# A change to a kernel

A Trainium2 kernel in Tile. Each change is traced through the code before it is run; then its result is given, and at the end why.

## The inputs

The reference program's inputs, by name, type and shape:

~~~text
x: float32 [2, 1024, 256]
ctx_1024: float32 [2, 77, 256]
mask_BxS2_bf1: bool [2, 77]
mask_Bx1x1xS2_ik0: int32 [2, 1, 1, 77]
L0_attn_Wq: float32 [256, 256]
L0_attn_Wk: float32 [256, 256]
L0_attn_Wv: float32 [256, 256]
L0_attn_Wo: float32 [256, 256]
L0_attn_W_down_kv: float32 [256, 64]
L0_attn_W_up_k: float32 [64, 256]
L0_attn_W_up_v: float32 [64, 256]
L0_xattn_Wq: float32 [256, 256]
L0_xattn_bq: float32 [256]
L0_xattn_Wk: float32 [256, 256]
L0_xattn_bk: float32 [256]
L0_xattn_Wv: float32 [256, 256]
L0_xattn_bv: float32 [256]
L0_xattn_Wo: float32 [256, 256]
L0_xattn_bo: float32 [256]
L0_ffn_w1: float32 [1024, 256]
L0_ffn_b1: float32 [1024]
L0_ffn_w2: float32 [256, 1024]
L0_ffn_b2: float32 [256]
L1_attn_Wq: float32 [256, 256]
L1_attn_bq: float32 [256]
L1_attn_Wk: float32 [256, 256]
L1_attn_bk: float32 [256]
L1_attn_Wv: float32 [256, 256]
L1_attn_bv: float32 [256]
L1_attn_Wo: float32 [256, 256]
L1_attn_bo: float32 [256]
L1_attn_random_matrix: float32 [16, 64]
L1_xattn_Wq: float32 [256, 256]
L1_xattn_bq: float32 [256]
L1_xattn_Wk: float32 [256, 256]
L1_xattn_bk: float32 [256]
L1_xattn_Wv: float32 [256, 256]
L1_xattn_bv: float32 [256]
L1_xattn_Wo: float32 [256, 256]
L1_xattn_bo: float32 [256]
L1_ffn_Wg: float32 [256, 8]
L1_ffn_bg: float32 [8]
L1_ffn_W1: float32 [8, 256, 1024]
L1_ffn_b1: float32 [8, 1024]
L1_ffn_W2: float32 [8, 1024, 256]
L1_ffn_b2: float32 [8, 256]
~~~

## The kernel

This version passes the check below. Parts that the changes do not touch are left out, as marked.

~~~python
from contextlib import ExitStack
import concourse.bass as bass
import concourse.tile as tile
from concourse import mybir
from concourse.masks import make_identity
from concourse._compat import with_exitstack
F32 = mybir.dt.float32
F32R = mybir.dt.float32r
BF16 = mybir.dt.bfloat16
U8 = mybir.dt.uint8
I32 = mybir.dt.int32
AF = mybir.ActivationFunctionType
# ... lines 13 to 15 left out
P = 128
B, S, D = 2, 1024, 256
H, HD = 16, 16
# ... lines 19 to 21 left out
NM = 64
KC = D // P
TPB = S // P
NT = B * TPB
BLK = 512
TPN = BLK // P
NBLK = S // BLK
NSLOT = 2 * NT + NE - 1
NG = 4
GP = 4
HA = HD + 1
VW = H * HA + 15
CLAMP = 10000.0
SAFE = 1000.0
MAGIC = 12582912.0
LN_EPS = 1e-5
C_BQ0, C_BK0, C_BQ1, C_BK1 = 0, 4, 8, 12
C_ABQ, C_ABK = 16, 18
C_B1 = 20
C_SEL = C_B1 + NE * (FF // P)
C_ROW = C_SEL + 1
C_HEAD = C_ROW + 1
NCOL = C_HEAD + 8
R_BV0, R_BO0, R_FB1, R_FB2 = 0, 256, 512, 1536
R_ABV, R_ABO, R_BV1, R_BO1, R_BG = 1792, 2048, 2304, 2560, 2816
NROW = 2824
@with_exitstack
def decoder_kernel(ctx: ExitStack, tc: tile.TileContext, a: dict, out: bass.AP):
    nc = tc.nc
    const = ctx.enter_context(tc.tile_pool(name="const", bufs=1))
    xpool = ctx.enter_context(tc.tile_pool(name="x", bufs=1))
    small = ctx.enter_context(tc.tile_pool(name="small", bufs=4))
    act = ctx.enter_context(tc.tile_pool(name="act", bufs=2))
    dram = ctx.enter_context(tc.tile_pool(name="dram", bufs=1, space=bass.MemoryType.DRAM))
    xn_rows = dram.tile([NT * P, D], F32, tag="xn_rows", name="xn_rows")
    def big():
        return ps_big.tile([P, 2, 512], F32, tag="big", name="big")
    def mm():
        return ps_mm.tile([P, 512], F32, tag="mm", name="mm")
    def tp():
        return ps_tp.tile([P, 512], F32, tag="tp", name="tp")
    xs = [xpool.tile([P, D], F32, tag=f"x{t}", name=f"x{t}") for t in range(NT)]
# ... lines 64 to 75 stand in the diff
        return (
            load_w(pool, f"x{l}_wq", NG * P),
            load_w(pool, f"x{l}_wk", NG * P),
            load_w(pool, f"x{l}_wv", D),
            load_w(pool, f"x{l}_wo", D),
        )
    ident = const.tile([P, P], F32, tag="ident", name="ident")
    make_identity(nc, ident)
    ident_h = const.tile([P, P], BF16, tag="ident_h", name="ident_h")
    nc.vector.tensor_copy(ident_h, ident)
    ones = const.tile([P, P], F32, tag="ones", name="ones")
    nc.gpsimd.memset(ones, 1.0)
    eps = const.tile([P, 1], F32, tag="eps", name="eps")
    nc.gpsimd.memset(eps, LN_EPS)
    def layernorm(b, put):
        mv = small.tile([P, TPB, 2], F32, tag="mv", name="mv")
        for i in range(TPB):
            st = small.tile([P, 6], F32, tag="st", name="st")
            nc.vector.bn_stats(st, xs[b * TPB + i])
            nc.vector.bn_aggr(mv[:, i, :], st)
        rstd = small.tile([P, TPB], F32, tag="rstd", name="rstd")
        nc.scalar.activation(rstd, mv[:, :, 1], AF.Sqrt, bias=eps)
        nc.vector.reciprocal(rstd, rstd)
        for i in range(TPB):
            xn = act.tile([P, D], F32, tag="xn", name="xn")
            nc.vector.tensor_scalar(
                xn, xs[b * TPB + i], mv[:, i, 0:1], rstd[:, i : i + 1], ALU.subtract, ALU.mult
            )
            put(i, xn)
    def layernorm_T(b, pool, tag):
        blocks = [pool.tile([P, KC, BLK], F32, tag=tag, name=tag) for _ in range(NBLK)]
        def put(i, xn):
# ... lines 108 to 110 left out
            n, j = divmod(i, TPN)
            nc.any.tensor_copy(
                blocks[n][:, :, j * P : (j + 1) * P],
                pt[:, : KC * P].rearrange("p (c t) -> p c t", c=KC),
            )
        layernorm(b, put)
        return blocks
    def add_row(t, off):
        nc.gpsimd.tensor_tensor(xs[t], xs[t], rows[:, off : off + D], ALU.add)
    def project_out(t, o, w):
        pt = tp()
        for c in range(KC):
            nc.tensor.transpose(pt[:, c * P : (c + 1) * P], o[:, c * P : (c + 1) * P], ident)
        oT = act.tile([P, KC, P], F32, tag="oT", name="oT")
        nc.any.tensor_copy(oT, pt[:, : KC * P].rearrange("p (c t) -> p c t", c=KC))
        pm = mm()
        for c in range(KC):
            nc.tensor.matmul(
                pm[:, :D], lhsT=oT[:, c, :], rhs=w[:, c, :], start=(c == 0), stop=(c == KC - 1)
            )
        nc.vector.tensor_tensor(xs[t], xs[t], pm[:, :D], ALU.add)
    def softmax_out(t, pv, w):
        pv3 = pv[:, : H * HA].rearrange("p (h e) -> p h e", e=HA)
        rden = small.tile([P, H, 1], F32, tag="rden", name="rden")
        nc.vector.reciprocal(rden, pv3[:, :, HD:HA])
        o = act.tile([P, H, HD], F32, tag="o", name="o")
        nc.vector.tensor_tensor(o, pv3[:, :, :HD], rden.to_broadcast([P, H, HD]), ALU.mult)
        project_out(t, o.rearrange("p h e -> p (h e)"), w)
    flag_t = const.tile([1, 1], I32, tag="flag_t", name="flag_t")
    with ExitStack() as ph:
# ... lines 141 to 154 stand in the diff
        wq = load_w(wp, "a0_wq", D)
        cols = const.tile([P, NCOL], F32, tag="cols", name="cols")
        nc.sync.dma_start(out=cols, in_=a["cols"])
        load_x(1)
        wo = load_w(wp, "a0_wo", D)
        e = wp.tile([P, 2, S], F32, tag="e", name="e")
        e_i = tw.tile([P, S], I32, tag="yf", name="e_i", bufs=1)
        nc.gpsimd.iota(e_i, pattern=[[1, S]], base=0, channel_multiplier=0)
        nc.vector.tensor_copy(e[:, 0, :], e_i)
        nc.scalar.activation(e[:, 1, :], e[:, 0, :], AF.Exp, scale=0.01 * 0.01)
        nc.scalar.activation(e[:, 0, :], e[:, 0, :], AF.Exp, scale=-0.01 * 0.01)
        QR, KR = 3, 2
# ... lines 167 to 194 stand in the diff
        for m in range(KC):
            for c in range(KC):
                nc.tensor.matmul(
                    pm[:, m * NM : (m + 1) * NM], lhsT=wkT[:, c, m * P : (m + 1) * P],
                    rhs=wd[:, c, :], start=(c == 0), stop=(c == KC - 1),
# ... lines 200 to 211 stand in the diff
                    ALU.subtract, ALU.mult,
                )
                pt = psum()
                for c in range(KC):
                    nc.tensor.transpose(
# ... lines 217 to 230 stand in the diff
            def qk(which, m, n):
                ns = slice(n * BLK, (n + 1) * BLK)
                pm = psum()
                if which:
                    nc.tensor.matmul(
                        pm, lhsT=wuk[:, m * P : (m + 1) * P], rhs=latT[:, ns],
                        start=True, stop=True,
                    )
# ... lines 239 to 245 stand in the diff
                nc.vector.scalar_tensor_tensor(
                    yf, pm.unsqueeze(1).to_broadcast([P, 2, BLK]), 1.0 if which else 1.0 / 16.0,
                    e[:, :, ns], ALU.mult, ALU.mult,
                )
                nc.vector.tensor_reduce(
                    amax[:, which, b * KC + m, n : n + 1], pm, AX.X, ALU.max,
                    apply_absolute_value=True,
                )
                yh = tw.tile([P, 2, BLK], F32R, tag="yh", name="yh")
                nc.scalar.copy(yh, yf)
                yl = tw.tile([P, 2, BLK], F32R, tag="yl", name="yl", bufs=1)
                nc.gpsimd.tensor_tensor(yl, yf, yh.bitcast(F32), ALU.subtract)
# ... lines 258 to 264 stand in the diff
            def vals(i):
                pm = psum()
                nc.tensor.matmul(
                    pm[:, :D], lhsT=latT[:, i * P : (i + 1) * P], rhs=wuv, start=True, stop=True
                )
                nc.scalar.copy(
# ... lines 271 to 284 stand in the diff
            src = kd[b][4 * g : 4 * g + 4].rearrange("(a s) r n v t -> s r a n v t", s=2)
            for s in range(2):
                nc.sync.dma_start(out=t[64 * s : 64 * s + RK].bitcast(F32), in_=src[s])
        units = [(b, g, n) for b in range(B) for g in range(NG) for n in range(NBLK)]
        def load_q(u):
            b, g, n = units[u]
# ... lines 291 to 302 stand in the diff
            if (qt, p, s, half) == (0, 0, 0, 0):
                tops[u] = small.tile([P, TPN, 4, 2], F32, tag="tops", name="tops", bufs=2)
            pm = ps_x.tile([P, 512], F32, tag="x", name="x")
            cut = min(max((n * TPN + qt + 1) * P - half * 512, 0), 512)
            for v, lo, hi in ((LOWER, 0, cut), (UPPER, cut, 512)):
                if hi > lo:
                    q, k = stacks(u, p, s, v)
                    nc.tensor.matmul(
                        pm[:, lo:hi], lhsT=q[:, qt * P : (qt + 1) * P],
                        rhs=k[:, half, lo:hi], start=True, stop=True,
                    )
            nc.vector.tensor_reduce(
                tops[u][:, qt, 2 * p + s, half : half + 1], pm, AX.X, ALU.max
            )
        def max_end(u):
            top = tops.pop(u)
            mx = small.tile([P, TPN, 4, 1], F32, tag="mx", name="mx")
            nc.vector.tensor_reduce(mx, top, AX.X, ALU.max)
            pm = ps_m.tile([P, 512], F32, tag="m", name="m")
            for qt in range(TPN):
# ... lines 323 to 336 stand in the diff
        def exp_job(u, step, j):
            b, g, n = units[u]
            p, s = divmod(j, 2)
            ps = ps_e.tile([P, 2, 512], F32, tag="e", name="e")
            psf = ps.rearrange("p a b -> p (a b)")
            pt = ptp.tile([P, 1024], F32, tag="pT", name="pT")
            if step < 2:
                v = (UPPER, LOWER)[n]
                q, k = stacks(u, p, s, v)
                for i in range(2):
                    kt = (1 - n) * TPN + 2 * step + i
                    nc.tensor.matmul(
                        ps[:, i, :], lhsT=k[:, kt // TPN, kt % TPN * P : (kt % TPN + 1) * P], rhs=q,
                        start=True, stop=True,
                    )
                nc.scalar.activation(pt, psf, AF.Exp)
            else:
                tt = step - 2
                kt = n * TPN + tt
                cut = (tt + 1) * P
                q, k = stacks(u, p, s, UPPER)
                nc.tensor.matmul(
                    ps[:, 0, 512 - cut :], lhsT=k[:, n, tt * P : cut], rhs=q[:, :cut],
                    start=True, stop=True,
                )
                q, k = stacks(u, p, s, LOWER)
                nc.tensor.matmul(
                    ps[:, 1, : 640 - cut], lhsT=k[:, n, tt * P : cut],
# ... lines 365 to 374 left out
                    out=d, in_=d, pattern=[[1, P]], compare_op=ALU.is_ge, fill=0.0, base=0,
                    channel_multiplier=-1,
                )
            pts[u, step, j] = pt
        pvs = {}
        def pv_job(u, step, i):
            b, g, n = units[u]
            if (step, i) == (0, 0):
                pvs[u] = ps_v.tile([P, 512], F32, tag="pv", name="pv")
            pv = pvs[u]
            if step < 2:
                kt = (1 - n) * TPN + 2 * step + i
                src, dst = slice(i * 512, (i + 1) * 512), slice(0, 512)
            else:
                tt = step - 2
                kt = n * TPN + tt
                cut = (tt + 1) * P
                src, dst = ((slice(0, cut), slice(0, cut)),
                            (slice(cut, 640), slice(cut - P, 512)))[i]
            for j in range(4):
                h = 4 * g + j
                nc.tensor.matmul(
                    pv[32 * j : 32 * j + 32, dst],
                    lhsT=vas[b][:, kt, h * HA : h * HA + 32],
                    rhs=pts[u, step, j][:, src],
                    start=(step == 0 and i == 0),
                    stop=(step == STEPS - 1 and i == 1),
                )
# ... lines 403 to 409 stand in the diff
            outs[u] = oT
        def norm_job(u):
            b, g, n = units[u]
            oT = outs.pop(u)
            pm = ps_m.tile([P, 512], F32, tag="m", name="m")
            for qt in range(TPN):
                nc.tensor.transpose(
# ... lines 417 to 426 stand in the diff
                rden.to_broadcast([P, TPN, 4, HD]),
                ALU.mult,
# ... lines 429 to 435 stand in the diff
            nc.scalar.copy(oT, pm[:, : KC * P].rearrange("p (c t) -> p c t", c=KC))
            for c in range(KC):
                nc.tensor.matmul(
                    pm[:, D : 2 * D], lhsT=oT[:, c, :], rhs=wo[:, c, :],
                    start=(c == 0), stop=(c == KC - 1),
                )
            t = b * TPB + i
            nc.vector.tensor_tensor(xs[t], xs[t], pm[:, D : 2 * D], ALU.add)
        def stats(b):
            mv = lp.tile([P, TPB, 2], F32, tag=f"mv{b}", name=f"mv{b}")
            for i in range(TPB):
                st = small.tile([P, 6], F32, tag="st", name="st")
                nc.vector.bn_stats(st, xs[b * TPB + i])
                nc.vector.bn_aggr(mv[:, i, :], st)
            rstd = lp.tile([P, TPB], F32, tag=f"rs{b}", name=f"rs{b}")
            nc.scalar.activation(rstd, mv[:, :, 1], AF.Sqrt, bias=eps)
            nc.vector.reciprocal(rstd, rstd)
            return mv, rstd
        turn = [0]
        def psum_first():
            turn[0] += 1
            if turn[0] % 3 == 0:
                return ps_m.tile([P, 512], F32, tag="m", name="m")
            return ps_x.tile([P, 512], F32, tag="x", name="x")
# ... lines 460 to 467 stand in the diff
        load_q(0)
        load_q(1)
        st1 = stats(1)
        for job in jobs[NFIRST:]:
            job()
        MAXES = [
            (qt, p, s, half)
            for qt in range(TPN) for p in range(2) for half in range(2) for s in range(2)
        ]
        todo = []
        def maxima(k):
            for _ in range(k):
                if todo:
                    job = todo.pop(0)
                    job()
        def add_maxima(u):
            if u < len(units):
                todo.extend(lambda m=m: max_job(u, *m) for m in MAXES)
                todo.append(lambda: max_end(u))
        for u in range(2):
            add_maxima(u)
        maxima(len(MAXES) + 1)
        LEAD = 8
        maxima(LEAD)
        late = []
        pend = []
        for u in range(len(units) + 1):
            if u < len(units):
                b, g, n = units[u]
                if u + 2 < len(units):
                    load_q(u + 2)
                if n == 0 and u + 2 < len(units):
# ... lines 500 to 514 stand in the diff
                         lambda u=u, step=step: pv_job(u, step, 1)]
                    )
                    if step == 1 and u:
                        late.insert(0, lambda u=u: norm_job(u - 1))
                def last(u=u):
                    pv_job(u, STEPS - 1, 1)
                    evac_job(u)
                pend[-1] = last
                if (g, n) == (0, 0) and b:
                    late.extend(lambda i=i: proj_job(b - 1, i) for i in range(TPB))
            else:
                while pend:
                    pend.pop(0)()
                while late:
                    late.pop(0)()
                norm_job(u - 1)
                for i in range(TPB):
                    proj_job(B - 1, i)
        am = small.tile([P, 2, B * KC, 1], F32, tag="am", name="am")
        nc.vector.tensor_reduce(am, amax, AX.X, ALU.max)
        nc.vector.tensor_tensor(am[:, 0], am[:, 0], am[:, 1], ALU.mult)
        pm = ps_m.tile([P, 512], F32, tag="m", name="m")
        for c in range(B * KC):
            nc.tensor.matmul(
                pm[:1, 8 * c : 8 * c + 8], lhsT=am[:, 0, c, :], rhs=cols[:, C_HEAD : C_HEAD + 8],
                start=True, stop=True,
            )
        top = small.tile([1, 1], F32, tag="gtop", name="gtop")
        nc.vector.tensor_reduce(top, pm[:1, : 8 * B * KC], AX.X, ALU.max)
        nc.vector.tensor_scalar(top, top, 16.0 * SAFE, None, ALU.is_le)
        nc.vector.tensor_scalar(top, top, -1.0, 1.0, ALU.mult, ALU.add)
        nc.vector.tensor_copy(flag_t, top)
    ps_big = ctx.enter_context(tc.tile_pool(name="ps_big", bufs=2, space=PSUM))
    ps_tp = ctx.enter_context(tc.tile_pool(name="ps_tp", bufs=2, space=PSUM))
    ps_mm = ctx.enter_context(tc.tile_pool(name="ps_mm", bufs=2, space=PSUM))
    const2 = ctx.enter_context(tc.tile_pool(name="const2", bufs=1))
    rows = const2.tile([P, NROW], F32, tag="rows", name="rows")
    nc.sync.dma_start(out=rows, in_=a["rows"].to_broadcast([P, NROW]))
    ctxT = load_w(const2, "ctxT", B * SK)
    mask0 = const2.tile([P, B * SK], U8, tag="mask0", name="mask0")
    nc.sync.dma_start(out=mask0, in_=a["mask0"].to_broadcast([P, B * SK]))
    mask1 = const2.tile([P, B * SK], I32, tag="mask1", name="mask1")
    nc.sync.dma_start(out=mask1, in_=a["mask1"].to_broadcast([P, B * SK]))
    wg = load_w(const2, "m_wg", NE)
    mb2 = load_w(const2, "m_b2", D, rows=NE)
    x0_ctx = ctx.enter_context(ExitStack())
    x0p = x0_ctx.enter_context(tc.tile_pool(name="x0p", bufs=1, side="right"))
    x_w = [load_xw(x0p, 0)]
    def general_attention():
        with ExitStack() as ph:
            wp = ph.enter_context(tc.tile_pool(name="a0w", bufs=1))
            for b in range(B):
                load_x(b)
            wk = load_w(wp, "a0_wk", D)
            wv = load_w(wp, "a0_wv", D)
            wd = load_w(wp, "a0_wd", NM)
            wuk = load_w(wp, "a0_wuk32", NG * P, rows=NM)
            wuv = load_w(wp, "a0_wuv", D, rows=NM)
            wq = load_w(wp, "a0_wq32", NG * P)
            wo = load_w(wp, "a0_wo", D)
            BAND = S + S - P
            band_i = wp.tile([P, BAND], I32, tag="band_i", name="band_i")
            nc.gpsimd.iota(band_i, pattern=[[1, BAND]], base=-(S - P), channel_multiplier=-1)
            band = wp.tile([P, BAND], F32, tag="band", name="band")
# ... lines 579 to 581 left out
            kvp = ph.enter_context(tc.tile_pool(name="a0kv", bufs=1))
            qp = ph.enter_context(tc.tile_pool(name="a0q", bufs=2))
            sp = ph.enter_context(tc.tile_pool(name="a0s", bufs=3))
            ptp = ph.enter_context(tc.tile_pool(name="a0pt", bufs=2))
# ... lines 586 to 589 left out
            def a0_scores(qz, kT, i, h):
                g, j = divmod(h, GP)
# ... lines 592 to 600 left out
                s = sp.tile([P, S], F32, tag="s", name="s")
# ... lines 602 to 605 left out
                off = S - P - i * P
                nc.vector.tensor_tensor_reduce(
                    out=s,
                    in0=s,
                    in1=band[:, off : off + S],
# ... lines 611 to 620 left out
            def a0_values(s, va, pv, h):
                pT = ptp.tile([P, TPB, P], F32, tag="pT", name="pT")
                for half in range(2):
# ... lines 624 to 629 left out
                    nc.scalar.copy(
# ... lines 631 to 642 left out
            for k in range(2):
                qz = kvp.tile([P, NG, GP, QT * P], F32, tag=f"qz{k}", name=f"qz{k}")
                nc.gpsimd.memset(qz, 0.0)
                qzs.append(qz)
            def a0_queries(xT, k):
                n, j = divmod(k * QT, TPN)
                for g in range(NG):
                    pm = mm()
                    for c in range(KC):
                        nc.tensor.matmul(
                            pm[:, : QT * P],
                            lhsT=wq[:, c, g * P : (g + 1) * P],
                            rhs=xT[n][:, c, j * P : (j + QT) * P],
# ... lines 656 to 658 left out
                    for jj in range(GP):
                        r = slice(32 * jj, 32 * jj + 32)
# ... lines 661 to 663 left out
            for b in range(B):
                xT = layernorm_T(b, qp, "xT")
                kT = kvp.tile([P, NG, S], F32, tag="kT", name="kT")
                va = kvp.tile([P, TPB, H, HA], F32, tag="va", name="va")
                nc.gpsimd.memset(va[:, :, :, HD:HA], 1.0)
                for n in range(NBLK):
                    kvT = kvp.tile([P, KC, BLK], F32, tag="kvT", name="kvT")
                    for m in range(KC):
                        pm = mm()
                        for w_i, w in enumerate((wk, wv)):
                            for c in range(KC):
                                nc.tensor.matmul(
                                    pm,
                                    lhsT=w[:, c, m * P : (m + 1) * P],
                                    rhs=xT[n][:, c, :],
# ... lines 679 to 682 left out
                    latT = qp.tile([NM, BLK], F32, tag="latT", name="latT")
                    pm = mm()
                    for c in range(KC):
                        nc.tensor.matmul(
                            pm[:NM, :], lhsT=wd[:, c, :], rhs=kvT[:, c, :],
                            start=(c == 0), stop=(c == KC - 1),
                        )
                    nc.any.tensor_copy(latT, pm[:NM, :])
                    for g in range(NG):
# ... lines 692 to 695 left out
                        nc.any.tensor_copy(kT[:, g, n * BLK : (n + 1) * BLK], pm)
                    for j in range(TPN):
# ... lines 698 to 702 left out
                        nc.any.tensor_copy(
                            va[:, n * TPN + j, :, :HD],
                            pm[:, :D].rearrange("p (h e) -> p h e", e=HD),
                        )
                a0_queries(xT, 0)
                ahead = []
                units = [(i, h) for i in range(TPB) for h in range(H)]
                LOOK = 2
                pv = None
                for u in range(len(units) + LOOK):
                    if u < len(units):
                        i, h = units[u]
                        k = i // QT
                        if h == 0 and i % QT == 0 and (k + 1) * QT < TPB:
                            a0_queries(xT, k + 1)
                        ahead.append(a0_scores(qzs[k % 2], kT, i, h))
                    if u >= LOOK:
# ... lines 720 to 725 left out
                        if h == H - 1:
                            pending.append((b * TPB + i, pv))
# ... lines 728 to 731 left out
    def xattn_prep(l, pool, mask_raw, neg):
# ... lines 733 to 745 left out
        for b in range(B):
            pm = mm()
            pm3 = pm[:, : NG * SK].rearrange("p (g k) -> p g k", k=SK)
            for g in range(NG):
# ... lines 750 to 757 left out
            kf = pool.tile([P, NG, SK], F32, tag="kf", name="kf")
            nc.vector.tensor_tensor(
                kf,
                pm3,
                cols[:, c_bk : c_bk + NG].unsqueeze(2).to_broadcast([P, NG, SK]),
                ALU.add,
            )
            nc.vector.tensor_tensor(
                kf, kf, m[:, b : b + 1, :].to_broadcast([P, NG, SK]), ALU.mult
            )
            nc.vector.tensor_tensor(
                kf, kf, mneg[:, b : b + 1, :].to_broadcast([P, NG, SK]), ALU.add
            )
            kb = pool.tile([P, NG, GP, SK], F32, tag=f"kb{b}", name=f"kb{b}")
# ... lines 772 to 776 left out
            keys.append(kb)
# ... lines 778 to 786 left out
            va = pool.tile([SK, H, HA], F32, tag=f"xva{b}", name=f"xva{b}")
            nc.gpsimd.memset(va[:, :, HD:HA], 1.0)
            nc.vector.tensor_tensor(
                va[:, :, :HD],
                pm[:SK, :D].rearrange("p (h e) -> p h e", e=HD),
                rows[:SK, r_bv : r_bv + D].rearrange("p (h e) -> p h e", e=HD),
                ALU.add,
            )
            vals.append(va)
        return keys, vals
    def xattn(l, mask_raw, neg):
        wq, _, _, wo = x_w[l]
        c_bq = (C_BQ0, C_BQ1)[l]
        r_bo = (R_BO0, R_BO1)[l]
        HH = H // 2
        with ExitStack() as ph:
            cp = ph.enter_context(tc.tile_pool(name=f"x{l}c", bufs=1))
            wk_p = ph.enter_context(tc.tile_pool(name=f"x{l}p", bufs=2))
            keys, vals = xattn_prep(l, cp, mask_raw, neg)
            pending = []
            def scores(qT, kb, j, half):
# ... lines 808 to 821 left out
                nc.vector.tensor_tensor(
                    s.rearrange("p (g j) k -> p g j k", j=GP),
                    ps4,
                    mx.to_broadcast([P, 2, GP, SK]),
# ... lines 826 to 850 left out
            for b in range(B):
                xT = layernorm_T(b, wk_p, "xT")
# ... lines 853 to 855 left out
                for n in range(NBLK):
                    qT = wk_p.tile([P, NG, BLK], F32, tag="xqT", name="xqT")
                    for g in range(NG):
                        pm = mm()
                        for c in range(KC):
                            nc.tensor.matmul(
                                pm, lhsT=wq[:, c, g * P : (g + 1) * P], rhs=xT[n][:, c, :],
# ... lines 863 to 868 left out
                    qTs.append(qT)
# ... lines 870 to 873 left out
                for u in range(len(units) + LOOK):
                    if u < len(units):
                        i, half = units[u]
                        ahead.append(scores(qTs[i // TPN], keys[b], i % TPN, half))
                    if u >= LOOK:
# ... lines 879 to 884 left out
                        if half == 1:
                            pending.append((b * TPB + i, pv))
                softmax_out(*pending.pop(0), wo)
    NFC = FF // P
    ff_ctx = ctx.enter_context(ExitStack())
    ffw = ff_ctx.enter_context(tc.tile_pool(name="ffw", bufs=1))
# ... lines 891 to 893 left out
    with tc.tile_pool(name="ffs", bufs=1) as fs:
        for name, rows_n, width, wqt in (("f_w1", D, FF, w1q), ("f_w2", FF, D, w2q)):
            w = load_w(fs, name, width, rows=rows_n)
# ... lines 897 to 905 left out
            wmean.append(mean)
# ... lines 907 to 915 left out
    def quantize(fq, src, amax, r, width, k):
# ... lines 917 to 921 left out
        nc.vector.tensor_scalar(src, src, r, sc, ALU.mult, ALU.mult)
        q = fq.tile([P, width], BF16, tag=f"q{k}", name=f"q{k}")
        nc.vector.tensor_scalar(q, src, MAGIC, MAGIC, ALU.add, ALU.subtract)
# ... lines 925 to 934 left out
    with tc.tile_pool(name="ffp", bufs=TPB + 1) as fp, tc.tile_pool(name="ffq", bufs=2) as fq:
        sq = fq.tile([P, FF], F32, tag="sq", name="sq", bufs=1)
        def rms(ssq, width, tag):
            r = small.tile([P, TPB], F32, tag=tag, name=tag)
            nc.scalar.activation(r, ssq, AF.Sqrt, bias=eps, scale=1.0 / width)
            nc.vector.reciprocal(r, r)
            return r
        def stats(src, width, ssq, amax, i):
            nc.scalar.activation(
                sq[:, :width], src, AF.Square, accum_out=ssq[:, i : i + 1]
            )
            nc.vector.tensor_reduce(
                amax[:, i : i + 1], src, AX.X, ALU.max, apply_absolute_value=True
            )
        for b in range(B):
# ... lines 950 to 952 left out
            def put(i, xn):
# ... lines 954 to 956 left out
                xns.append(xk)
# ... lines 958 to 963 left out
            for i in range(TPB):
# ... lines 965 to 977 left out
                nc.vector.scalar_tensor_tensor(
# ... lines 979 to 981 left out
                    rows[:, R_FB1 : R_FB1 + FF],
# ... lines 983 to 987 left out
                hs.append(h)
# ... lines 989 to 1003 left out
    w1_ctx = ctx.enter_context(ExitStack())
    w1p = w1_ctx.enter_context(tc.tile_pool(name="w1p", bufs=1, side="right"))
    la_w = [load_w(w1p, f"a1_w{n}", D) for n in "qkvo"]
    rm = load_w(w1p, "a1_rm", 8 * NM, rows=P)
    x_w.append(load_xw(w1p, 1))
    NPR = H // 2
    with ExitStack() as ph:
        kp_p = ph.enter_context(tc.tile_pool(name="a1k", bufs=1))
        lp = ph.enter_context(tc.tile_pool(name="a1p", bufs=2))
        wq, wk, wv, wo = la_w
        def features(dst, ps):
            psf = ps.rearrange("p a b -> p (a b)")
            e = lp.tile([P, 1024], F32, tag="e", name="e")
# ... lines 1017 to 1019 left out
        for b in range(B):
            xT = layernorm_T(b, lp, "xT")
            for i in range(TPB):
                add_row(b * TPB + i, R_ABO)
            kf = kp_p.tile([P, TPB, H * NM], F32, tag="kf", name="kf")
            va = kp_p.tile([P, TPB, H, HA], F32, tag="lva", name="lva")
            nc.gpsimd.memset(va[:, :, :, HD:HA], 1.0)
            qTs = []
            for n in range(NBLK):
                qkT = []
                for w, c_b, tag in ((wk, C_ABK, "lkT"), (wq, C_ABQ, "lqT")):
                    yT = lp.tile([P, KC, BLK], F32, tag=tag, name=tag)
                    for m in range(KC):
                        pm = mm()
                        for c in range(KC):
                            nc.tensor.matmul(
                                pm, lhsT=w[:, c, m * P : (m + 1) * P], rhs=xT[n][:, c, :],
# ... lines 1037 to 1041 left out
                    qkT.append(yT)
                kT, qT = qkT
                qTs.append(qT)
                for j in range(TPN):
                    i = n * TPN + j
                    pm = mm()
                    for c in range(KC):
                        nc.tensor.matmul(
                            pm[:, :D], lhsT=xT[n][:, c, j * P : (j + 1) * P], rhs=wv[:, c, :],
                            start=(c == 0), stop=(c == KC - 1),
                        )
                    nc.vector.tensor_tensor(
                        va[:, i, :, :HD],
                        pm[:, :D].rearrange("p (h e) -> p h e", e=HD),
                        rows[:, R_ABV : R_ABV + D].rearrange("p (h e) -> p h e", e=HD),
# ... lines 1057 to 1075 left out
            kv = lp.tile([P, NPR, 2, HA], F32, tag="kv", name="kv")
            nc.gpsimd.memset(kv, 0.0)
            pm4 = pm[:, : H * HA].rearrange("p (a h e) -> p a h e", h=2, e=HA)
            nc.vector.tensor_copy(kv[:NM, :, 0, :], pm4[:NM, :, 0, :])
            nc.vector.tensor_copy(kv[NM:, :, 1, :], pm4[NM:, :, 1, :])
            for n in range(NBLK):
                qf = kp_p.tile([P, NPR, BLK], F32, tag="qf", name="qf")
                for pp in range(NPR // 2):
                    ps = big()
                    for k in range(2):
                        m, col = divmod(2 * pp + k, NPR // 2)
# ... lines 1087 to 1096 left out
                for j in range(TPN):
# ... lines 1098 to 1106 left out
                    pm3 = pm[:, : H * HA].rearrange("p (h e) -> p h e", e=HA)
                    den = small.tile([P, H, 1], F32, tag="den", name="den")
                    nc.vector.tensor_scalar(den, pm3[:, :, HD:HA], 256.0e-6, None, ALU.max)
                    nc.vector.reciprocal(den, den)
                    o = act.tile([P, H, HD], F32, tag="o", name="o")
                    nc.vector.tensor_tensor(
                        o, pm3[:, :, :HD], den.to_broadcast([P, H, HD]), ALU.mult
                    )
                    project_out(b * TPB + n * TPN + j, o.rearrange("p h e -> p (h e)"), wo)
    mw = ctx.enter_context(tc.tile_pool(name="mw", bufs=1))
# ... lines 1117 to 1124 left out
    mw2_p = ctx.enter_context(tc.tile_pool(name="mw2", bufs=1))
# ... lines 1126 to 1131 left out
    mp = ctx.enter_context(tc.tile_pool(name="mp", bufs=2))
    rt_ctx = ctx.enter_context(ExitStack())
    rt = rt_ctx.enter_context(tc.tile_pool(name="rt", bufs=1))
    rt2 = rt_ctx.enter_context(tc.tile_pool(name="rt2", bufs=2))
# ... lines 1136 to 1155 left out
    def pick(g):
# ... lines 1157 to 1159 left out
        nc.vector.tensor_tensor(hot, g, best.to_broadcast(SH), ALU.is_equal)
        rank = rt2.tile(SH, F32, tag="rank", name="rank")
        nc.vector.tensor_scalar(rank, hot, -float(NE), None, ALU.mult)
        nc.vector.tensor_tensor(rank, rank, eidx.to_broadcast(SH), ALU.add)
        first = small.tile([P, NT, 1], F32, tag="first", name="first")
        nc.vector.tensor_reduce(first, rank, AX.X, ALU.min)
        nc.vector.tensor_tensor(hot, rank, first.to_broadcast(SH), ALU.is_equal)
        return best, hot
    g = rt.tile(SH, F32, tag="g", name="g")
    for b in range(B):
        def put(i, xn):
# ... lines 1171 to 1175 left out
            xT = act.tile([P, KC, P], F32, tag="oT", name="oT")
            nc.any.tensor_copy(xT, pt[:, : KC * P].rearrange("p (c t) -> p c t", c=KC))
            pm = mm()
            for c in range(KC):
                nc.tensor.matmul(
                    pm[:, :NE], lhsT=xT[:, c, :], rhs=wg[:, c, :],
                    start=(c == 0), stop=(c == KC - 1),
                )
            nc.vector.tensor_tensor(g[:, t, :], pm[:, :NE], rows[:, R_BG : R_BG + NE], ALU.add)
# ... lines 1185 to 1187 left out
    nc.vector.tensor_tensor(g, g, top.to_broadcast(SH), ALU.subtract)
# ... lines 1189 to 1191 left out
    nc.vector.tensor_tensor(g, g, top.to_broadcast(SH), ALU.mult)
# ... lines 1193 to 1198 left out
    pm = mm()
# ... lines 1200 to 1202 left out
    def running(src, n, pool, tag):
        k = 1
        while k < n:
            t = pool.tile(list(src.shape), F32, tag=tag, name=tag)
            nc.vector.tensor_copy(t[:, :k, :], src[:, :k, :])
            nc.vector.tensor_tensor(t[:, k:, :], src[:, k:, :], src[:, : n - k, :], ALU.add)
            src, k = t, 2 * k
        return src
# ... lines 1211 to 1219 left out
    nc.vector.tensor_tensor(
        full,
        cum[:, NT - 1, :].unsqueeze(2).to_broadcast([P, NE, NT]),
        jidx.to_broadcast([P, NE, NT]),
# ... lines 1224 to 1231 left out
    nc.vector.tensor_tensor(
        pos, pos, start.rearrange("p e o -> p o e").to_broadcast(SH), ALU.add
    )
    past = rt.tile([1, NSLOT, NE], F32, tag="past", name="past")
    nc.vector.tensor_tensor(
        past,
        csl[:1].rearrange("p e o -> p o e").to_broadcast([1, NSLOT, NE]),
        sidx[:1].rearrange("p o s -> p s o").to_broadcast([1, NSLOT, NE]),
# ... lines 1240 to 1253 left out
    for k, h in enumerate((h1, h2)):
        hp = rt2.tile(SH, F32, tag="hp", name="hp")
        nc.vector.tensor_tensor(hp, h, pos, ALU.mult)
        nc.vector.tensor_reduce(q_pos[:, k, :].unsqueeze(2), hp, AX.X, ALU.add)
# ... lines 1258 to 1271 left out
    pm = mm()
    SHR = [P, NT, P]
    SHS = [P, NT, NSLOT]
    for k, bk in enumerate((b1, b2)):
        ts = slice(k * NT, (k + 1) * NT)
        hot_r = rt.tile(SHR, F32, tag="hot_r", name="hot_r")
        nc.vector.tensor_tensor(
            hot_r, pidx.to_broadcast(SHR), q_row[:, ts, :].to_broadcast(SHR), ALU.is_equal
        )
        hot_s = rt.tile([P, NT, 3, NSLOT], F32, tag="hot_s", name="hot_s")
        nc.vector.tensor_tensor(
            hot_s[:, :, 0, :], sidx.to_broadcast(SHS), q_s[:, ts, :].to_broadcast(SHS),
            ALU.is_equal,
        )
        nc.vector.tensor_tensor(
            hot_s[:, :, 1, :], hot_s[:, :, 0, :], tok.unsqueeze(2).to_broadcast(SHS), ALU.mult
        )
        nc.vector.tensor_tensor(
            hot_s[:, :, 2, :], hot_s[:, :, 0, :], bk.to_broadcast(SHS), ALU.mult
# ... lines 1291 to 1309 left out
    nc.vector.tensor_tensor(gw, h1, b1.to_broadcast(SH), ALU.mult)
    nc.vector.tensor_tensor(h2, h2, b2.to_broadcast(SH), ALU.mult)
# ... lines 1312 to 1317 left out
        pm = mm()
# ... lines 1319 to 1322 left out
    sp = ctx.enter_context(tc.tile_pool(name="sp", bufs=2))
    xg_p = ctx.enter_context(tc.tile_pool(name="xg", bufs=4))
# ... lines 1325 to 1370 left out
        pm = mm()
# ... lines 1372 to 1401 left out
def kernel(**inputs):
# ... lines 1403 to 1407 left out
    def heads32(w):
        o = np.zeros(w.shape[:-1] + (H, 32), w.dtype)
        o[..., :HD] = w.reshape(w.shape[:-1] + (H, HD))
        return o.reshape(w.shape[:-1] + (H * 32,))
    def per_group(v, fill):
        o = heads32(v).reshape(H, 32).copy()
        o[:, HD] = fill
        return o.reshape(NG, P).T
# ... lines 1416 to 1433 left out
    rows = [
# ... lines 1435 to 1440 left out
    rm = np.zeros((8, HD, 8, NM), np.float32)
    for j in range(8):
        rm[j, :, j, :] = x["L1_attn_random_matrix"]
    ins = {
        "x": x["x"].reshape(B * S, D),
        "cols": np.concatenate(cols, axis=1),
        "rows": np.concatenate(rows)[None, :],
# ... lines 1448 to 1453 left out
        "a0_wkT": x["L0_attn_Wk"].T,
        "a0_wvT": x["L0_attn_Wv"].T,
# ... lines 1456 to 1463 left out
        "a1_rm": rm.reshape(P, 8 * NM),
# ... lines 1465 to 1484 left out
    out = nc.dram_tensor("out", (B * S, D), F32, kind="ExternalOutput").ap()
# ... lines 1486 to 1488 left out
    return r.results[0]["out"].reshape(B, S, D)
~~~

## The check

Each version is built for the chip and then run in the instruction-level simulator with its race detector on. The run must end, and the outputs must be finite and agree with the reference within bounds. A version can fail by a data race, a semaphore race, a deadlock, NaN or inf, wrong values, a read of memory that it has not written, or a refusal by the build. The simulator fills memory that was never written with NaN and refuses most reads of bytes that still belong to an earlier tile. Tile gives a tile its slot at its first write; tiles of one tag take their slots in the order in which the code first writes them, while other ready work may be reordered; a deadlock over slots is found when the kernel is built. The race detector takes semaphore waits and drains, with what follows from them, as order. Queue order serves between TensorE's matmuls and transposes, except in the row-tile case below; on another engine it does not order a compute instruction's write after an earlier compute instruction's read, whatever the distance. It also counts as data races, when nothing orders them, two engines on one PSUM bank and 32-partition quadrant, reads included; two matmuls from different row tiles of one tiling mode into one bank and quadrant; and two Pool instructions in which different Q7 cores both read or both write the same 16 partitions, the cores being counted from each operand's start partition. A wait on an engine's compute instruction covers its earlier compute instructions. Most reads of SBUF or PSUM bytes last written under another tensor's name are refused, padding included.

## Change 1, to the kernel above

~~~diff
--- before.py
+++ after.py
@@ -64,12 +64,13 @@
     def load_x(b):
         for t in range(b * TPB, (b + 1) * TPB):
             nc.sync.dma_start(out=xs[t], in_=a["x"][t * P : (t + 1) * P, :])
-    def load_w(pool, name, width, rows=D):
+    def load_w(pool, name, width, rows=D, tag=None):
+        tag = tag or name
         if rows <= P:
-            w = pool.tile([rows, width], F32, tag=name, name=name)
+            w = pool.tile([rows, width], F32, tag=tag, name=name)
             nc.sync.dma_start(out=w, in_=a[name])
         else:
-            w = pool.tile([P, rows // P, width], F32, tag=name, name=name)
+            w = pool.tile([P, rows // P, width], F32, tag=tag, name=name)
             nc.sync.dma_start(out=w, in_=a[name].rearrange("(c p) n -> p c n", p=P))
         return w
     def load_xw(pool, l):
@@ -141,14 +142,14 @@
         lp = ph.enter_context(tc.tile_pool(name="a0l", bufs=1))
         wp = ph.enter_context(tc.tile_pool(name="a0w", bufs=1))
         tw = ph.enter_context(tc.tile_pool(name="a0t", bufs=2))
-        ptp = ph.enter_context(tc.tile_pool(name="a0pt", bufs=8))
+        ptp = ph.enter_context(tc.tile_pool(name="a0pt", bufs=7))
         ps_e = ph.enter_context(tc.tile_pool(name="a0e", bufs=2, space=PSUM))
         ps_x = ph.enter_context(tc.tile_pool(name="a0x", bufs=2, space=PSUM))
         ps_v = ph.enter_context(tc.tile_pool(name="a0v", bufs=1, space=PSUM))
         ps_m = ph.enter_context(tc.tile_pool(name="a0m", bufs=1, space=PSUM))
         load_x(0)
-        wkT = load_w(wp, "a0_wkT", D)
-        wvT = load_w(wp, "a0_wvT", D)
+        wkT = load_w(tw, "a0_wkT", D, tag="yh")
+        wvT = load_w(tw, "a0_wvT", D, tag="yh")
         wd = load_w(wp, "a0_wd", NM)
         wuk = load_w(wp, "a0_wuk", D, rows=NM)
         wuv = load_w(wp, "a0_wuv", D, rows=NM)
@@ -167,28 +168,27 @@
         qst, kst = [], []
         for r in range(KR):
             t = lp.tile([P, 2, NBLK, 2, BLK], F32R, tag=f"kst{r}", name=f"kst{r}")
-            nc.gpsimd.tensor_copy(
+            nc.scalar.copy(
                 t.rearrange("p a n v t -> p (a n v t)"),
                 cols[:, C_ROW : C_ROW + 1].to_broadcast([P, 4 * S]),
             )
             kst.append(t)
         for r in range(QR):
-            t = lp.tile([P, 2, 2, BLK], F32R, tag=f"qst{r}", name=f"qst{r}")
+            t = lp.tile([P, 2, 2, 2, BLK], F32R, tag=f"qst{r}", name=f"qst{r}")
             nc.gpsimd.memset(t.bitcast(F32), 0.0)
             qst.append(t)
         RQ, RK = 3 * HD + 1, 3 * HD
-        qd, kd, vas, os_ = [], [], [], []
+        qd, kd, vas = [], [], []
         for b in range(B):
             qd.append(dram.tile([H, RQ, NBLK, 2, BLK], F32, tag=f"qd{b}", name=f"qd{b}"))
             kd.append(dram.tile([H, RK, NBLK, 2, BLK], F32, tag=f"kd{b}", name=f"kd{b}"))
             nc.sync.dma_start(
                 out=qd[b][:, RK].rearrange("h n v t -> h (n v) t"),
-                in_=qst[0][:H, 0, :1, :].bitcast(F32).to_broadcast([H, 2 * NBLK, BLK]),
+                in_=qst[0][:H, 0, 0, :1, :].bitcast(F32).to_broadcast([H, 2 * NBLK, BLK]),
             )
             va = lp.tile([P, TPB, VW], F32, tag=f"va{b}", name=f"va{b}")
             nc.gpsimd.memset(va, 1.0)
             vas.append(va)
-            os_.append(lp.tile([P, TPB, D], F32, tag=f"o{b}", name=f"o{b}"))
         nc.vector.tensor_tensor(wkT, wkT, wvT, ALU.add)
         wl = wp.tile([P, KC, NM], F32, tag="wl", name="wl")
         pm = ps_m.tile([P, 512], F32, tag="m", name="m")
@@ -200,12 +200,14 @@
                 )
         nc.scalar.copy(wl.rearrange("p c n -> p (c n)"), pm[:, : KC * NM])
         amax = lp.tile([P, 2, B * KC, NBLK], F32, tag="amax", name="amax")
-        def prep_jobs(b, mvr, psum):
-            xT = tw.tile([P, KC, S], F32, tag="xT", name="xT", bufs=1)
+        def prep_jobs(b, mvr, psum, queue):
+            xTs = {}
             latT = tw.tile([NM, S], F32, tag="latT", name="latT", bufs=1)
             mv, rstd = mvr
-            jobs = []
             def norm(i):
+                if i % TPN == 0:
+                    xTs[i // TPN] = tw.tile([P, KC, BLK], F32, tag="xT", name="xT", bufs=1)
+                xT = xTs[i // TPN]
                 xn = act.tile([P, D], F32, tag="xn", name="xn")
                 nc.vector.tensor_scalar(
                     xn, xs[b * TPB + i], mv[:, i, 0:1], rstd[:, i : i + 1],
@@ -217,14 +219,14 @@
                         pt[:, c * P : (c + 1) * P], xn[:, c * P : (c + 1) * P], ident
                     )
                 nc.scalar.copy(
-                    xT[:, :, i * P : (i + 1) * P],
+                    xT[:, :, i % TPN * P : (i % TPN + 1) * P],
                     pt[:, : KC * P].rearrange("p (c t) -> p c t", c=KC),
                 )
             def lat(n):
                 pm = psum()
                 for c in range(KC):
                     nc.tensor.matmul(
-                        pm[:NM, :], lhsT=wl[:, c, :], rhs=xT[:, c, n * BLK : (n + 1) * BLK],
+                        pm[:NM, :], lhsT=wl[:, c, :], rhs=xTs[n][:, c, :],
                         start=(c == 0), stop=(c == KC - 1),
                     )
                 nc.scalar.copy(latT[:, n * BLK : (n + 1) * BLK], pm[:NM, :])
@@ -239,7 +241,7 @@
                 else:
                     for c in range(KC):
                         nc.tensor.matmul(
-                            pm, lhsT=wq[:, c, m * P : (m + 1) * P], rhs=xT[:, c, ns],
+                            pm, lhsT=wq[:, c, m * P : (m + 1) * P], rhs=xTs[n][:, c, :],
                             start=(c == 0), stop=(c == KC - 1),
                         )
                 yf = tw.tile([P, 2, BLK], F32, tag="yf", name="yf", bufs=1)
@@ -258,7 +260,7 @@
                 dst = (qd, kd)[which][b]
                 parts = (yh, yl, yh) if which else (yh, yh, yl)
                 for r, y in enumerate(parts):
-                    nc.sync.dma_start(
+                    queue.dma_start(
                         out=dst[8 * m : 8 * m + 8, r * HD : (r + 1) * HD, n, :, :],
                         in_=y.bitcast(F32),
                     )
@@ -271,14 +273,12 @@
                     vas[b][:, i, : H * HA].rearrange("p (h e) -> p h e", e=HA)[:, :, :HD],
                     pm[:, :D].rearrange("p (h e) -> p h e", e=HD),
                 )
-            h = TPN
-            jobs += [lambda i=i: norm(i) for i in range(h)]
-            jobs += [lambda: lat(0), lambda: qk(1, 0, 0), lambda: qk(0, 0, 0)]
-            jobs += [lambda i=i: norm(i) for i in range(h, 2 * h)]
-            jobs += [lambda: lat(1), lambda: qk(1, 0, 1), lambda: qk(0, 0, 1)]
+            jobs = []
+            for n in range(NBLK):
+                jobs += [lambda i=i: norm(i) for i in range(n * TPN, (n + 1) * TPN)]
+                jobs += [lambda n=n: lat(n)]
+                jobs += [lambda n=n, m=m, w=w: qk(w, m, n) for m in range(KC) for w in (1, 0)]
             jobs += [lambda i=i: vals(i) for i in range(TPB)]
-            for n in range(NBLK):
-                jobs += [lambda n=n: qk(1, 1, n), lambda n=n: qk(0, 1, n)]
             return jobs
         def load_k(b, g):
             t = kst[(b * NG + g) % KR]
@@ -291,12 +291,11 @@
             t = qst[u % QR]
             src = qd[b][4 * g : 4 * g + 4, :, n].rearrange("(a s) r v t -> s r a v t", s=2)
             for s in range(2):
-                nc.sync.dma_start(out=t[64 * s : 64 * s + RQ].bitcast(F32), in_=src[s])
+                nc.sync.dma_start(out=t[64 * s : 64 * s + RQ, s].bitcast(F32), in_=src[s])
         LOWER, UPPER = (0, 1), (1, 0)
         def stacks(u, p, s, v):
             b, g, n = units[u]
-            r = slice(64 * s, 64 * s + 64)
-            return qst[u % QR][r, p, v[0], :], kst[(b * NG + g) % KR][r, p, :, v[1], :]
+            return qst[u % QR][:, s, p, v[0], :], kst[(b * NG + g) % KR][:, p, :, v[1], :]
         tops = {}
         def max_job(u, qt, p, s, half):
             b, g, n = units[u]
@@ -323,14 +322,14 @@
                 nc.tensor.transpose(
                     pm[:4, qt * P : (qt + 1) * P], mx[:, qt, :, 0], ident
                 )
-            mT = tw.tile([4, BLK], F32R, tag="mT", name="mT")
+            mT = tw.tile([4, BLK], F32R, tag="mT", name="mT", bufs=1)
             nc.vector.tensor_scalar(mT, pm[:4, :], -1.0, None, ALU.mult)
-            for p in range(2):
+            for j in range(4):
+                p, s = divmod(j, 2)
+                r = 64 * s + RK
                 nc.sync.dma_start(
-                    out=qst[u % QR][RK : RK + 65 : 64, p, :, :].bitcast(F32),
-                    in_=mT[2 * p : 2 * p + 2, :].bitcast(F32).unsqueeze(1).to_broadcast(
-                        [2, 2, BLK]
-                    ),
+                    out=qst[u % QR][r : r + 1, s, p, :, :].bitcast(F32),
+                    in_=mT[j : j + 1, :].bitcast(F32).unsqueeze(1).to_broadcast([1, 2, BLK]),
                 )
         pts = {}
         STEPS = 6
@@ -403,7 +402,7 @@
             if i == 1:
                 for j in range(4):
                     del pts[u, step, j]
-        outs = {}
+        outs, outq = {}, {}
         def evac_job(u):
             oT = tw.tile([P, BLK], F32, tag="oT", name="oT")
             nc.scalar.copy(oT, pvs.pop(u))
@@ -417,10 +416,12 @@
                     pm[:, qt * P : (qt + 1) * P], oT[:, qt * P : (qt + 1) * P], ident
                 )
             pm4 = pm.rearrange("p (q j e) -> p q j e", j=4, e=32)
+            if b not in outq:
+                outq[b] = lp.tile([P, TPB, D], F32, tag="oq", name="oq")
             rden = small.tile([P, TPN, 4, 1], F32, tag="rden", name="rden")
             nc.vector.reciprocal(rden, pm4[:, :, :, HD : HD + 1])
             nc.vector.tensor_tensor(
-                os_[b][:, n * TPN : (n + 1) * TPN, 64 * g : 64 * g + 64].rearrange(
+                outq[b][:, n * TPN : (n + 1) * TPN, 64 * g : 64 * g + 64].rearrange(
                     "p q (j d) -> p q j d", d=HD
                 ),
                 pm4[:, :, :, :HD],
@@ -429,7 +430,7 @@
             )
         def proj_job(b, i):
             pm = ps_m.tile([P, 512], F32, tag="m", name="m")
-            o = os_[b][:, i, :]
+            o = outq[b][:, i, :]
             for c in range(KC):
                 nc.tensor.transpose(pm[:, c * P : (c + 1) * P], o[:, c * P : (c + 1) * P], ident)
             oT = act.tile([P, KC, P], F32, tag="oT", name="oT")
@@ -460,8 +461,8 @@
         def psum_later():
             return ps_m.tile([P, 512], F32, tag="m", name="m")
         st0 = stats(0)
-        jobs = prep_jobs(0, st0, psum_first)
-        NFIRST = TPB + 6
+        jobs = prep_jobs(0, st0, psum_first, nc.sync)
+        NFIRST = TPB + 2 + 3 * KC + 1 + 1
         for job in jobs[:NFIRST]:
             job()
         load_k(0, 0)
@@ -500,15 +501,15 @@
                     load_k(*units[u + 2][:2])
                 add_maxima(u + 2)
                 if u == 0:
-                    late.extend(prep_jobs(1, st1, psum_later))
+                    late.extend(prep_jobs(1, st1, psum_later, nc.gpsimd))
                 for step in range(STEPS):
                     for j in range(4):
                         exp_job(u, step, j)
                         k = step * 4 + j
                         maxima((k + 1) * 33 // 24 - k * 33 // 24)
-                        if j % 2 and pend:
+                        if j in (1, 2) and pend:
                             pend.pop(0)()
-                        elif late and j % 2 == 0:
+                        elif late and j in (0, 3):
                             late.pop(0)()
                     pend.extend(
                         [lambda u=u, step=step: pv_job(u, step, 0),
~~~

### Trace

1. Hunks in order, facts only.
 - `load_w` gains a `tag`.
 - `ptp` goes from 8 to 7 buffers. `wkT` and `wvT` move into `tw` under tag "yh" (2 slots).
 - The `kst` fill moves to ScalarE. `qst` becomes [P, s, p, v, BLK], 16 KiB. `os_` is dropped.
 - `prep_jobs` gains `queue`; `xT` becomes one half-length tile per n, one slot; the job order changes.
 - `load_q`, `stacks` and `max_end` use the s index, and `mT` gets 1 buffer.
 - `outq[b]` replaces `os_[b]`: `lp`, tag "oq".
 - NFIRST changes, batch 1 uses the gpsimd queue, and the pops move to j in (1, 2) for `pend` and (0, 3) for `late`.

2. Do the "yh" slots hold stale bytes? `wkT` and `wvT` are [128, 2, 256] F32, 2 KiB each; `yh` is 4 KiB. The weights are last read by the `wl` matmuls, which precede every `qk`. `nc.scalar.copy(yh, yf)` writes all 4 KiB before any read. Both slots are free in time.

3. `kst` fill: `[P, 4 * S]` is 4096 elements, and 2·2·2·512 = 4096. `cols` is loaded by an earlier DMA. `load_k` then replaces rows 0..47 and 64..111, and the other rows keep the finite `cols` value.

4. Can full 128-row contractions mix heads? The `qst` memset zeroes the whole tile. `load_q` writes only rows 64s..64s+48 of section s, so the other half stays zero and multiplies finite `kst` values. The destination `t[64*s : 64*s + RQ, s]` is [49, 2, 2, 512], and the source `s r a v t` at s is also [49, 2, 2, 512]. The `qd` zero row comes from `qst[0][:H, 0, 0, :1, :]`, [16, 1, 512], broadcast to 4. The products are those of one head.

5. `max_end`: for j = 3, p = 1, s = 1, r = 112; it writes `[112:113, 1, 1]`, [1, 2, 512], from `mT[3:4]`. The four j values cover each (p, s), in the order of `2 * p + s` in `tops`. With one `mT` buffer, the next write waits only for these four DMAs, which depend on nothing later.

6. `xT` with one slot: the batch order is norms 0..3, lat(0), four `qk` at n = 0, then norm(4), which first writes the second tile. All readers of the first precede it. `vals` reads only `latT`. NFIRST = 8+2+6+1+1 = 18, which is exactly the norms, lats and `qk`s, so `qd` and `kd` of batch 0 are written before `load_q(0)`. Batch 1 has 26 jobs and 12 `late` pops per unit, so they end in unit 2, before unit 6 calls `load_q(8)`. The gpsimd DMAs neither cast nor transpose.

7. Are seven `pT` slots enough? At a middle step four tiles of the previous step are live. j = 0, 1, 2 take three, making seven. After j = 2 the second `pv_job` has been emitted, so the write of j = 3 waits for matmuls earlier in the code. It closes.

8. Space: known sizes in bytes are x 16384; lp 32768+49152+18368+8192+64+192 = 108736; wp 15360; tw 30720; ptp 28672; act 6144; const about 1728; small about 2300. The sum is about 210,050 against about 212,800. The growth over the old version is +24 KiB for `qst`, less 8 (o), 4 (pT), 4 (weights), 4 (xT) and 2 (mT), or +2 KiB. Tags in lines left out keep this from being exact; no overflow follows from the printed lines.

9. `outq`: `lp` has `bufs=1`, and both batches use tag "oq", so there is one slot. `if b not in outq` makes a second tile at the first `norm_job` of batch 1. Are all readers of the first tile, `proj_job(0, 0..7)`, emitted before that?
 - Unit 8 is (1, 0, 0). norm_job(7) is inserted after its step 1 and popped at step 2, j = 0. After all six steps, `late.extend(... proj_job(b - 1, i) ...)` adds eight jobs.
 - Unit 9, step 0: j = 0 and j = 3 pop proj 0 and 1. Step 1: j = 0 and j = 3 pop proj 2 and 3.
 - After step 1, `late.insert(0, lambda u=u: norm_job(u - 1))` puts norm_job(8) in front of proj 4..7.
 - Step 2, j = 0 pops norm_job(8), which has b = 1 and writes `outq[1]`. Proj 4..7 of batch 0, which read `outq[0]`, come later in the code.

10. Can the scheduler pull proj 4..7 ahead? norm_job(8) first transposes into `pm = ps_m.tile(... tag="m")`, and `ps_m` has `bufs=1`. Its `tensor_tensor` reads that `pm` and writes `outq[1]`, so `pm` is not released until "oq" is free. Each later `proj_job` starts with its own tile of tag "m", and tiles of one tag are first written in code order. proj_job(0, 4) therefore waits for the `pm` of norm_job(8); norm_job(8) waits for "oq"; "oq" waits for proj_job(0, 4..7). The cycle is closed on every schedule. The old `os_` had tags o0 and o1, so the same job order had no such wait.

11. Remaining: `proj_job` reads `outq[b]` at run time of the job, so `outq[0]` is still the right handle. The final branch runs the batch 1 projections after norm_job(15), which is sound by itself.

12. Weighing: head separation, `pT` slots, `xT` reuse and the maxima rows hold. Space is tight but not shown to overflow. The single "oq" slot with norm_job(8) ahead of proj_job(0, 4..7), locked by the single "m" bank, is certain. The forecast is a slot deadlock found when the kernel is built.

Verdict before the run: it deadlocks (chance of passing: 4 in 100).

### Result

The version deadlocked.

~~~text
DeadlockException: Deadlock detected!
Tile oq_3923 (needed by I-3926, InstTensorTensor from kernel.py::423) is waiting for a slot of tag 'oq' (without tag= or offset=, a tile's tag is its name) of pool 'a0l' (bufs=1); all of that tag's slots are held by oq_1153.
Tile m_3970 (needed by I-3971, InstMatmult from kernel.py::435) is waiting for a slot of tag 'm' (without tag= or offset=, a tile's tag is its name) of pool 'a0m' (bufs=1); all of that tag's slots are held by m_3918.
If the tiles on a line above must be live at the same time, raise bufs= for their tag or give some of them another tag.
  line 1487, in kernel: with tile_.TileContext(nc) as tc:
~~~

## Trying a fix

Steps 9 and 10 found this: `oq_3923` is the second `outq` tile, its writer I-3926 belongs to norm_job(8), and `oq_1153` is batch 0's tile. `m_3918` is norm_job(8)'s bank, and `m_3970` with I-3971 belongs to proj_job(0, 4). The repair reorders those jobs, since space is tight.

~~~diff
--- before.py
+++ after.py
@@ -517,5 +517,6 @@
                     )
                     if step == 1 and u:
-                        late.insert(0, lambda u=u: norm_job(u - 1))
+                        at = len(late) if b and units[u - 1][1:] == (0, 0) else 0
+                        late.insert(at, lambda u=u: norm_job(u - 1))
                 def last(u=u):
                     pv_job(u, STEPS - 1, 1)
~~~

Only norm_job(8) moves: it now follows proj_job(0, 4..7), which pop in steps 2 and 3 of unit 9, and pops itself at step 4, j = 0. Every reader of the first "oq" tile then precedes the second. Its `oT` waits longer, but evac_job(9) comes only in unit 10 and two slots exist. No bytes are added. The tight space total and faults that the deadlock hid remain the main risks. Chance of passing: 77 in 100.

The patched version passed the check.

The run confirms that the reordered jobs build and pass; the patched version was not run on a chip. The patch cures the fault, and keeps every part of the change; norm_job(8) is issued four `late` pops later. "Only norm_job(8) moves" is false: projections 4 to 7 each pop one place earlier. A second "oq" slot is another place, but 8192 bytes on step 8's sum exceed about 212,800.

## Why change 1 failed

The rule comes from the stated slot order: tiles of one tag are first written in code order, and a slot is freed only after its last reader. With one slot, every reader of the first tile must therefore be able to finish before the second tile's first write. Before the change, `os_` gave each batch its own tag, so norm_job(8) did not have to wait for batch 0's projections 4 to 7.

On a chip. The build stops while the instructions are being ordered, so no program exists and nothing reaches a chip.

The trace in hindsight. The forecast was right, and by the real cause. Steps 9 and 10, which decide the case, hold: the message names the same two waits. Recounted and found right: NFIRST 18, batch 1's 26 jobs ending in unit 2, seven `pT` tiles at j = 2, and the printed byte sums. Step 2's "last read by the `wl` matmuls" fits `wkT` alone: `wvT` is last read by the addition before them, which leaves the step's conclusion as it is. Step 8 rested partly on left-out lines and said so. The patched version keeps the head split, the 7 `ptp` buffers, the "yh" sharing and the single `xT` and `mT` slots, and it passed, so those doubts are settled for the check.

To carry over. When per-batch buffers are merged into one tag with a single slot, run the job queue by hand up to the second tile's first write, and check that no reader of the first tile has to wait for that write. A reader emitted after the write may still run first if nothing that it needs waits for that write; here it needs a slot that the job of that write holds, that of a one-slot PSUM tag.
